# Partition-major layout for the routing slot table: new destination arithmetic in `settle`, and clearing the table through `tab`

A Trainium2 kernel in raw Bass, reviewed for correctness before it was run.

## The reference

~~~python
import numpy as np
import jax
import jax.numpy as jnp
def _softmax(x, axis=-1):
    return jax.nn.softmax(x, axis=axis)
def _gelu(x):
    return jax.nn.gelu(x, approximate=True)
def _silu(x):
    return jax.nn.silu(x)
def _sigmoid(x):
    return jax.nn.sigmoid(x)
def _layernorm(x, axis=-1, eps=1e-05):
    m = jnp.mean(x, axis=axis, keepdims=True)
    v = jnp.var(x, axis=axis, keepdims=True)
    return (x - m) / jnp.sqrt(v + eps)
def _scatter_add(tgt, idx, src, axis=0):
    return tgt.at[idx].add(src)
def _segment_sum(src, seg, n):
    return jax.ops.segment_sum(src, seg, n)
kernel_name = 'mk_prb_d1_jaxref_r4_a04eaa'
def setup_inputs(seed: int=0):
    np.random.seed(seed)
    _w = jnp.asarray
    def _L0_attn_setup():
        import jax, jax.numpy as jnp
        import numpy as np
        B, L, E, H, WINDOW = (4, 256, 256, 16, 4)
        D = E // H
        SCALING = D ** (-0.5)
        def _get_relative_embeddings(emb, length):
            pad_length = max(length - (WINDOW + 1), 0)
            if pad_length > 0:
                emb = jnp.pad(emb, ((0, 0), (pad_length, pad_length), (0, 0)))
            start = max(WINDOW + 1 - length, 0)
            return emb[:, start:start + 2 * length - 1]
        def _rel_to_abs(x):
            bh, length, _ = x.shape
            x = jnp.pad(x, ((0, 0), (0, 0), (0, 1)))
            xf = x.reshape(bh, length * 2 * length)
            xf = jnp.pad(xf, ((0, 0), (0, length - 1)))
            xfin = xf.reshape(bh, length + 1, 2 * length - 1)
            return xfin[:, :length, length - 1:]
        def _abs_to_rel(x):
            bh, length, _ = x.shape
            x = jnp.pad(x, ((0, 0), (0, 0), (0, length - 1)))
            xf = x.reshape(bh, length * (2 * length - 1))
            xf = jnp.pad(xf, ((0, 0), (length, 0)))
            xfin = xf.reshape(bh, length, 2 * length)
            return xfin[:, :, 1:]
        key = jax.random.key(seed)
        ks = jax.random.split(key, 12)
        s = E ** (-0.5)
        return {'hidden_states': jax.random.normal(ks[0], (B, L, E), dtype=jnp.float32), 'Wq': jax.random.normal(ks[1], (E, E), dtype=jnp.float32) * s, 'bq': jnp.zeros((E,), dtype=jnp.float32), 'Wk': jax.random.normal(ks[2], (E, E), dtype=jnp.float32) * s, 'bk': jnp.zeros((E,), dtype=jnp.float32), 'Wv': jax.random.normal(ks[3], (E, E), dtype=jnp.float32) * s, 'bv': jnp.zeros((E,), dtype=jnp.float32), 'Wo': jax.random.normal(ks[4], (E, E), dtype=jnp.float32) * s, 'bo': jnp.zeros((E,), dtype=jnp.float32), 'emb_rel_k': jax.random.normal(ks[5], (1, 2 * WINDOW + 1, D), dtype=jnp.float32) * SCALING, 'emb_rel_v': jax.random.normal(ks[6], (1, 2 * WINDOW + 1, D), dtype=jnp.float32) * SCALING}
    _L0_attn_in = _L0_attn_setup()
    def _L0_ffn_setup():
        import jax, jax.numpy as jnp
        import numpy as np
        HIDDEN = 256
        FFN = 1024
        NUM_EXPERTS = 8
        TOP_K = 2
        BATCH, SEQ = (2, 512)
        key = jax.random.key(seed)
        ks = jax.random.split(key, 6)
        s_h = 1.0 / np.sqrt(HIDDEN)
        s_f = 1.0 / np.sqrt(FFN)
        return {'hidden_states': jax.random.normal(ks[0], (BATCH, SEQ, HIDDEN), jnp.float32), 'gate_w': jax.random.uniform(ks[1], (HIDDEN, NUM_EXPERTS), jnp.float32, -s_h, s_h), 'gate_b': jax.random.uniform(ks[2], (NUM_EXPERTS,), jnp.float32, -s_h, s_h), 'w1': jax.random.uniform(ks[3], (NUM_EXPERTS, HIDDEN, FFN), jnp.float32, -s_h, s_h), 'w3': jax.random.uniform(ks[4], (NUM_EXPERTS, HIDDEN, FFN), jnp.float32, -s_h, s_h), 'w2': jax.random.uniform(ks[5], (NUM_EXPERTS, FFN, HIDDEN), jnp.float32, -s_f, s_f)}
    _L0_ffn_in = _L0_ffn_setup()
    _d = {'L0_attn_hidden_states': _L0_attn_in['hidden_states'], 'L0_attn_Wq': _L0_attn_in['Wq'], 'L0_attn_bq': _L0_attn_in['bq'], 'L0_attn_Wk': _L0_attn_in['Wk'], 'L0_attn_bk': _L0_attn_in['bk'], 'L0_attn_Wv': _L0_attn_in['Wv'], 'L0_attn_bv': _L0_attn_in['bv'], 'L0_attn_Wo': _L0_attn_in['Wo'], 'L0_attn_bo': _L0_attn_in['bo'], 'L0_attn_emb_rel_k': _L0_attn_in['emb_rel_k'], 'L0_attn_emb_rel_v': _L0_attn_in['emb_rel_v'], 'L0_ffn_gate_w': _L0_ffn_in['gate_w'], 'L0_ffn_gate_b': _L0_ffn_in['gate_b'], 'L0_ffn_w1': _L0_ffn_in['w1'], 'L0_ffn_w3': _L0_ffn_in['w3'], 'L0_ffn_w2': _L0_ffn_in['w2']}
    _x0 = _d['L0_attn_hidden_states']
    _d['L0_attn_hidden_states'] = jax.random.normal(jax.random.fold_in(jax.random.key(seed), 1), (4, 1024, 256), dtype=_x0.dtype)
    del _x0
    return _d
def reference(L0_attn_hidden_states, L0_attn_Wq, L0_attn_bq, L0_attn_Wk, L0_attn_bk, L0_attn_Wv, L0_attn_bv, L0_attn_Wo, L0_attn_bo, L0_attn_emb_rel_k, L0_attn_emb_rel_v, L0_ffn_gate_w, L0_ffn_gate_b, L0_ffn_w1, L0_ffn_w3, L0_ffn_w2):
    def _L0_attn_ref(hidden_states, Wq, bq, Wk, bk, Wv, bv, Wo, bo, emb_rel_k, emb_rel_v):
        import jax, jax.numpy as jnp
        import numpy as np
        B, L, E, H, WINDOW = (4, 256, 256, 16, 4)
        D = E // H
        SCALING = D ** (-0.5)
        def _get_relative_embeddings(emb, length):
            pad_length = max(length - (WINDOW + 1), 0)
            if pad_length > 0:
                emb = jnp.pad(emb, ((0, 0), (pad_length, pad_length), (0, 0)))
            start = max(WINDOW + 1 - length, 0)
            return emb[:, start:start + 2 * length - 1]
        def _rel_to_abs(x):
            bh, length, _ = x.shape
            x = jnp.pad(x, ((0, 0), (0, 0), (0, 1)))
            xf = x.reshape(bh, length * 2 * length)
            xf = jnp.pad(xf, ((0, 0), (0, length - 1)))
            xfin = xf.reshape(bh, length + 1, 2 * length - 1)
            return xfin[:, :length, length - 1:]
        def _abs_to_rel(x):
            bh, length, _ = x.shape
            x = jnp.pad(x, ((0, 0), (0, 0), (0, length - 1)))
            xf = x.reshape(bh, length * (2 * length - 1))
            xf = jnp.pad(xf, ((0, 0), (length, 0)))
            xfin = xf.reshape(bh, length, 2 * length)
            return xfin[:, :, 1:]
        bsz, tgt_len, _ = hidden_states.shape
        def shape(t):
            return t.reshape(bsz, tgt_len, H, D).transpose(0, 2, 1, 3).reshape(bsz * H, tgt_len, D)
        q = shape((hidden_states @ Wq + bq) * SCALING)
        k = shape(hidden_states @ Wk + bk)
        v = shape(hidden_states @ Wv + bv)
        src_len = k.shape[1]
        attn_weights = jnp.einsum('btd,bsd->bts', q, k)
        rel_k = _get_relative_embeddings(emb_rel_k, src_len)
        rel_logits = jnp.einsum('btd,md->btm', q, rel_k[0])
        attn_weights = attn_weights + _rel_to_abs(rel_logits)
        attn_probs = jax.nn.softmax(attn_weights, axis=-1)
        attn_output = jnp.einsum('bts,bsd->btd', attn_probs, v)
        rel_v = _get_relative_embeddings(emb_rel_v, src_len)
        rel_weights = _abs_to_rel(attn_probs)
        attn_output = attn_output + jnp.einsum('btm,md->btd', rel_weights, rel_v[0])
        out = attn_output.reshape(bsz, H, tgt_len, D).transpose(0, 2, 1, 3).reshape(bsz, tgt_len, E)
        return out @ Wo + bo
    def _L0_ffn_ref(hidden_states, gate_w, gate_b, w1, w3, w2):
        import jax, jax.numpy as jnp
        import numpy as np
        HIDDEN = 256
        FFN = 1024
        NUM_EXPERTS = 8
        TOP_K = 2
        BATCH, SEQ = (2, 512)
        B, S, D = hidden_states.shape
        T = B * S
        x = hidden_states.reshape(T, D)
        logits = x @ gate_w + gate_b
        probs = jax.nn.softmax(logits.astype(jnp.float32), axis=-1)
        top_w, top_idx = jax.lax.top_k(probs, TOP_K)
        top_w = top_w / jnp.sum(top_w, axis=-1, keepdims=True)
        combine = jnp.zeros((T, NUM_EXPERTS), jnp.float32)
        combine = combine.at[jnp.arange(T)[:, None], top_idx].set(top_w)
        combine = combine.astype(x.dtype)
        h = jax.nn.silu(jnp.einsum('td,edf->tef', x, w1)) * jnp.einsum('td,edf->tef', x, w3)
        out_e = jnp.einsum('tef,efd->ted', h, w2)
        out = jnp.einsum('ted,te->td', out_e, combine)
        return out.reshape(B, S, D)
    x = L0_attn_hidden_states
    xn = _layernorm(x, axis=-1)
    x = x + _L0_attn_ref(xn, L0_attn_Wq, L0_attn_bq, L0_attn_Wk, L0_attn_bk, L0_attn_Wv, L0_attn_bv, L0_attn_Wo, L0_attn_bo, L0_attn_emb_rel_k, L0_attn_emb_rel_v) + _L0_ffn_ref(xn, L0_ffn_gate_w, L0_ffn_gate_b, L0_ffn_w1, L0_ffn_w3, L0_ffn_w2)
    return x
_drawn_inputs = setup_inputs
def setup_inputs(seed=0):
    import zlib
    import numpy as np
    out = dict(_drawn_inputs(seed))
    spreads = {'L0_attn_bq': (0.0, 0.8),
     'L0_attn_bk': (0.0, 0.8),
     'L0_attn_bv': (0.0, 0.1),
     'L0_attn_bo': (0.0, 0.1)}
    factors = {'L0_attn_emb_rel_k': 8.0, 'L0_attn_emb_rel_v': 8.0, 'L0_ffn_gate_b': 3.805}
    for name, (base, spread) in spreads.items():
        noise = np.random.default_rng([zlib.crc32(name.encode()), seed]).standard_normal(out[name].shape)
        drawn = base * np.exp(spread * noise) if base else spread * noise
        out[name] = jnp.asarray(drawn.astype(out[name].dtype))
    for name, factor in factors.items():
        out[name] = (out[name] * factor).astype(out[name].dtype)
    return out
~~~

## The kernel before

This version passed the check below.

Parts that the change does not touch are left out, as marked.

~~~python
import concourse.bass as bass
from concourse import mybir
from contextlib import ExitStack
F32 = mybir.dt.float32
BF16 = mybir.dt.bfloat16
F16 = mybir.dt.float16
ALU = mybir.AluOpType
ACT = mybir.ActivationFunctionType
AX = mybir.AxisListType
P = 128
NB, L, E = 4, 1024, 256
H, D = 16, 16
T = NB * L
NT = T // P
TB = L // P
KC = E // P
CH = 512
NC = T // CH
CT = CH // P
W = 4
NM = 2 * W + 1
HG = 4
NG = NB * H // HG
VW = 32
PARTS = 2
Q_PARTS = (0, 0, 1)
K_PARTS = (1, 0, 0)
ROWS = len(Q_PARTS) * D
MROWS = 2
SIDE = P // 2
STACK = SIDE + MROWS
ONE = 2.0 ** 15
SPREAD = 4.0
REACH = 2.0 ** 27 / SPREAD ** 2
BW = P + 2 * W
X = 8
F = 1024
FC = F // P
TS = 2 * P
XE = E + 4
NS = 2 * T // TS + X - 1
FAR = -1e30
LOW = -3e38
HIDE = L + (TB - 1) * P
EPS = 1e-5
ST = TS // P
NPC = 4
XUP, WUP, TINY = 2.0 ** 11, 2.0 ** 14, 1e-30
# ... lines 49 to 51 left out
def scratch(nc):
    def dram(name, shape, dt):
        return nc.dram_tensor(name, shape, dt, kind="Internal").ap()
# ... lines 55 to 64 left out
def held_over(nc, ctx, stacks):
    def sb(name, shape, dt=F32):
        return ctx.enter_context(nc.sbuf_tensor(name, shape, dt))
    def sem(name):
        return ctx.enter_context(nc.semaphore(name))
# ... lines 70 to 93 left out
def stacks_in(nc, ctx):
    def sems(name):
        return [ctx.enter_context(nc.semaphore(f"{name}{i}")) for i in range(2)]
    return dict(
        qs=ctx.enter_context(nc.sbuf_tensor("qs", [P, 2, HG, L], F16)),
        ks=ctx.enter_context(nc.sbuf_tensor("ks", [P, 2, HG, L], F16)),
        in1=sems("in1_"), in2=sems("in2_"))
def stores_out(nc, ctx, held):
    def sem(name):
        return ctx.enter_context(nc.semaphore(name))
# ... lines 104 to 123 left out
def norm_and_project(nc, c, dr, x, Wq, bq, Wk, bk, Wv, bv, rel_k, gate_w, gate_b, band, logits, size, w1, w3, wsum, stacks, stores, held):
    with ExitStack() as ctx:
        def sb(name, shape, dt=F32):
            return ctx.enter_context(nc.sbuf_tensor("a_" + name, shape, dt))
        def ps(name, shape, dt=F32):
            return ctx.enter_context(nc.psum_tensor("a_" + name, shape, dt))
        def sem(name):
            return ctx.enter_context(nc.semaphore("a_" + name))
# ... lines 132 to 174 left out
        N_LOAD = 3 + 2 + 2 + 1 + 8 + 2
        RELW = NM * H
        RG = RELW + X
# ... lines 178 to 180 left out
        with nc.Block() as block:
            @block.sync
            def _(sp):
# ... lines 184 to 186 left out
                for i, src in enumerate((bq, bk)):
                    sp.dma_start(bcol[:, i, :], src.rearrange("(k p) -> p k", p=P),
                                 allow_slow_non_contiguous=True).then_inc(w_in, 16)
                    sp.dma_start(brow[:, i, :], src.rearrange("(o e) -> o e", o=1).broadcast_to([P, E])).then_inc(w_in, 16)
                sp.dma_start(bvb[:], bv.rearrange("(o e) -> o e", o=1).broadcast_to([P, E])).then_inc(w_in, 16)
                for h in range(8):
                    sp.dma_start(relk[h * D:(h + 1) * D, :], rel_k[0].rearrange("m d -> d m"),
                                 allow_slow_non_contiguous=True).then_inc(w_in, 16)
                sp.dma_start(gw[:], gate_w.rearrange("(k p) e -> p k e", p=P)).then_inc(w_in, 16)
                sp.dma_start(gb[:], gate_b.rearrange("(o e) -> o e", o=1).broadcast_to([P, X])).then_inc(w_in, 16)
                sp.wait_ge(const_ok, 1)
                for a in (dr["k"], dr["v"]):
# ... lines 199 to 206 left out
                def put_part(n, b, u, p):
                    sp.wait_ge(part_ok[p], n + 1)
                    for a, parts in enumerate((dr["sq"], dr["sk"])):
                        for k in range(KC):
                            rows = parts[p, b, 2 * k:2 * k + 2, :, :, u * CH:(u + 1) * CH].rearrange("g h d c -> (g h d) c")
                            sp.dma_start(rows, part[p][:, a * KC + k, :]).then_inc(st_part[p], 16)
                def chunk(n, u, b):
                    put_xn_next(n)
# ... lines 215 to 253 left out
            def _(dve):
                def normed(n):
                    STEPS = 4
# ... lines 257 to 311 left out
                def sizes():
# ... lines 313 to 333 left out
                    then(nc.vector.tensor_scalar(size[:, 2:3], size[:, 2:3], REACH, 1.0, ALU.mult, ALU.min))
                    nc.vector.tensor_scalar(size[:, 2:3], size[:, 2:3], float(D) ** -0.5, None, ALU.mult).then_inc(most_ok, 1)
                normed(0)
                sizes()
# ... lines 338 to 460 left out
class Route:
    def __init__(self, nc, ctx, logits, dst, meta, spare, table, iota_e, slot_expert):
        def sb(name, shape, dt=F32):
            return ctx.enter_context(nc.sbuf_tensor("r_" + name, shape, dt))
        def sem(name):
            return ctx.enter_context(nc.semaphore("r_" + name))
# ... lines 467 to 477 left out
        self.eq, self.cand = self.scan[:, 0], self.scan[:, 1]
        self.first = sb("first", [P, 2, NT])
        self.hot = sb("hot", [P, 2, NT, X])
        self.rest = sb("rest", [P, NT, X])
# ... lines 482 to 486 left out
        self.over = sb("over", [P, X, T // TS])
        self.slots = sb("slots", [P, X])
        self.ends = sb("ends", [P, 2, X])
        self.start = sb("start", [P, X])
        self.place = sb("place", [P, NT, X])
        self.pick = sb("pick", [P, 2, NT, X])
        self.where = sb("where", [P, 2, NT])
        self.past = sb("past", [P, NS, X])
        self.made, self.chain, self.gap_ok, self.eg_ok = sem("made"), sem("chain"), sem("gap_ok"), sem("eg_ok")
        self.chosen_ok, self.count_ok, self.dst_ok = sem("chosen_ok"), sem("count_ok"), sem("dst_ok")
        self.steps = 0
    CONST = 9
    def constants(self, pool):
# ... lines 500 to 513 left out
        then(nc.gpsimd.tensor_copy(self.meta[:, :, 0], self.iota_t[:, 0:NT]))
        then(nc.gpsimd.tensor_copy(self.spare[:], self.iota_t[:, NT:NT + 1]))
        assert count[0] == self.CONST
    def gates(self, act):
# ... lines 518 to 527 left out
    def choose(self, dve):
        nc = self.nc
        iota_e, first, hot, rest, scan, ends = self.iota_e, self.first, self.hot, self.rest, self.scan, self.ends
        place, meta, eg, m, slot_expert = self.place, self.meta, self.eg, self.m, self.slot_expert
        def then(ins):
# ... lines 533 to 535 left out
        def over_x(a):
            return a.rearrange("p (n o) -> p n o", o=1).broadcast_to([P, NT, X])
        def over_n(a):
            return a.rearrange("p (o e) -> p o e", o=1).broadcast_to([P, NT, X])
        dve.wait_ge(self.made, self.CONST)
        then(nc.vector.tensor_scalar(self.iota_k[:], self.iota_i[:, 0:T // TS], float(TS), None, ALU.mult))
        for k, src in ((0, self.logits), (1, rest)):
            then(nc.vector.tensor_reduce(m[:, k, :], src[:], AX.X, ALU.max))
            then(nc.vector.tensor_tensor(self.eq, src[:], over_x(m[:, k, :]), ALU.is_equal))
            then(nc.vector.scalar_tensor_tensor(out=self.cand, in0=self.eq, scalar=-float(X), in1=over_n(iota_e[:]),
                                                op0=ALU.mult, op1=ALU.add))
            then(nc.vector.tensor_reduce(first[:, k, :], self.cand, AX.X, ALU.min))
            then(nc.vector.tensor_scalar_add(first[:, k, :], first[:, k, :], float(X)))
            then(nc.vector.tensor_tensor(hot[:, k], over_n(iota_e[:]), over_x(first[:, k, :]), ALU.is_equal))
            if k == 0:
                then(nc.vector.scalar_tensor_tensor(out=rest[:], in0=hot[:, 0], scalar=FAR, in1=self.logits[:],
# ... lines 552 to 554 left out
    def settle(self, dve):
        nc = self.nc
        iota_e, first, hot, rest, scan, ends = self.iota_e, self.first, self.hot, self.rest, self.scan, self.ends
        place, meta, eg, m, slot_expert = self.place, self.meta, self.eg, self.m, self.slot_expert
        def then(ins):
            self.steps += 1
            ins.then_inc(self.chain, 1)
        def over_x(a):
            return a.rearrange("p (n o) -> p n o", o=1).broadcast_to([P, NT, X])
        def over_n(a):
            return a.rearrange("p (o e) -> p o e", o=1).broadcast_to([P, NT, X])
        KMAX = T // TS
        dve.wait_ge(self.eg_ok, 1)
        then(nc.vector.tensor_scalar_add(self.sg[:], eg[:], 1.0))
        yield
        then(nc.vector.tensor_copy(meta[:, :, 3], first[:, 0, :]))
        yield
        then(nc.vector.reciprocal(rest[:, :, 0], self.sg[:]))
        yield
        then(nc.vector.tensor_tensor(meta[:, :, 1], eg[:], rest[:, :, 0], ALU.mult))
        yield
        then(nc.vector.tensor_tensor(meta[:, :, 2], rest[:, :, 0], meta[:, :, 1], ALU.subtract))
        yield
        dve.wait_ge(self.count_ok, 1)
        total = self.counts[:, 1]
        then(nc.vector.tensor_copy(scan[:, 0], total))
        yield
        a, step = 0, 1
        while step < NT:
            then(nc.vector.tensor_copy(scan[:, 1 - a, 0:step, :], scan[:, a, 0:step, :]))
            yield
            then(nc.vector.tensor_tensor(scan[:, 1 - a, step:, :], scan[:, a, step:, :], scan[:, a, 0:NT - step, :], ALU.add))
            yield
            a, step = 1 - a, 2 * step
        then(nc.vector.tensor_tensor(self.over[:], scan[:, a, NT - 1, :].rearrange("p (e o) -> p e o", o=1).broadcast_to([P, X, KMAX]),
                                     self.iota_k[:].rearrange("p (o k) -> p o k", o=1).broadcast_to([P, X, KMAX]), ALU.is_gt))
        yield
        then(nc.vector.tensor_reduce(self.slots[:], self.over[:], AX.X, ALU.add))
        yield
        then(nc.vector.tensor_copy(ends[:, 0, :], self.slots[:]))
        yield
        b, step = 0, 1
        while step < X:
            then(nc.vector.tensor_copy(ends[:, 1 - b, 0:step], ends[:, b, 0:step]))
            yield
            then(nc.vector.tensor_tensor(ends[:, 1 - b, step:], ends[:, b, step:], ends[:, b, 0:X - step], ALU.add))
            yield
            b, step = 1 - b, 2 * step
        then(nc.vector.tensor_tensor(self.start[:], ends[:, b, :], self.slots[:], ALU.subtract))
        yield
        then(nc.vector.tensor_scalar(self.start[:], self.start[:], float(TS), None, ALU.mult))
        yield
        then(nc.vector.tensor_tensor(place[:], scan[:, a], total, ALU.subtract))
        yield
        then(nc.vector.tensor_tensor(place[:], place[:], self.counts[:, 0], ALU.add))
        yield
        then(nc.vector.tensor_tensor(place[:], place[:], over_n(self.start[:]), ALU.add))
        yield
        for k in range(2):
            then(nc.vector.tensor_tensor(self.pick[:, k], hot[:, k], place[:], ALU.mult))
            yield
            then(nc.vector.tensor_reduce(self.where[:, k, :], self.pick[:, k], AX.X, ALU.add))
            yield
        then(nc.vector.tensor_tensor(self.past[:], self.iota_s[:].rearrange("p (s o) -> p s o", o=1).broadcast_to([P, NS, X]),
                                     ends[:, b, :].rearrange("p (o e) -> p o e", o=1).broadcast_to([P, NS, X]), ALU.is_ge))
        yield
        then(nc.vector.tensor_reduce(slot_expert[:], self.past[:], AX.X, ALU.add))
        yield
        then(nc.vector.tensor_scalar_min(slot_expert[:], slot_expert[:], float(X - 1)))
        yield
        then(nc.vector.tensor_copy(self.table[:], slot_expert[0:1, :]))
        yield
        nc.vector.tensor_copy(self.dst[:], self.where[:].rearrange("p k n -> p n k")).then_inc(self.dst_ok, 1)
def attention(nc, c, dr, stacks, stores, held, band, bmax, neg, oa, logits, dst, meta, spare, table, iota_e, slot_expert, wsum, w1, w3, w2, Wo, bo, rel_v):
    XS = 2 * TB * HG
    X1 = TB * HG
    FOLDS = 4
    MLEAD = 9
    AHEAD = 46
    LEADS = [AHEAD - XS] + [min(12 + 2 * (g - 1), 20) for g in range(1, NG)]
    TURN0, TURN1 = 22, 59
    HALF = X1 // 2
    FIRST_ROWS = 2 * MROWS * HG
    COUNT_AT, SETTLE_AT = 1, 2
    NEAR_AT, BATCH = 4, 3
    B1, B2, BP = 2, 3, 4
    SUMS = 5
    SPREAD_AT = 26
    N_SUMS = -(-(NT + ST) // SUMS)
    with ExitStack() as ctx:
        def sb(name, shape, dt=F32):
            return ctx.enter_context(nc.sbuf_tensor("t_" + name, shape, dt))
        def ps(name, shape, dt=F32):
            return ctx.enter_context(nc.psum_tensor("t_" + name, shape, dt))
        def sem(name):
            return ctx.enter_context(nc.semaphore("t_" + name))
        def sems(name):
            return [sem(f"{name}{i}") for i in range(2)]
        qs, ks, in1, in2 = stacks["qs"], stacks["ks"], stacks["in1"], stacks["in2"]
        lows, highs = slice(0, ROWS), slice(SIDE, STACK + ROWS)
        vx = sb("vx", [P, 2, TB, HG * VW])
        vv = held["area"][:, 0].rearrange("p (u i v) -> p u i v", u=2, v=HG * D)
        pr = sb("pr", [P, BP, HG, CH])
        mx = sb("mx", [P, HG, TB])
        seen = held["area"][:, 3].bitcast(BF16).rearrange("p (u l) -> p u l", u=2)
        mparts = sb("mparts", [P, 4, HG, TB], F16)
        mt = sb("mt", [2 * HG * TB, P], F16)
        ot = sb("ot", [P, CH])
        zero = sb("zero", [P, ST, XE])
        tab, token, tab_in, token_ok = (held[n] for n in ("tab", "token", "tab_in", "token_ok"))
        CHUNK = 8 * ST
        qw = stores["vrow"][:, 0:2, :]
        kw = held["kw"]
        dot = sb("dot", [P, 2, NM * H])
        sent, zero_ok, zero_out = sem("sent"), sem("zero_ok"), sem("zero_out")
        sums_out = sem("sums_out")
        win_in = sems("win_in")
        mul_ok, sum_ok, band_ok, fold_ok = sem("mul_ok"), sem("sum_ok"), sem("band_ok"), sem("fold_ok")
        tail_ok, share_ok = sem("tail_ok"), sem("share_ok")
        s1 = ps("s1", [P, B1, L])
        s2 = ps("s2", [P, B2, CH])
        po = ps("po", [P, CH])
        vin, pad_ok, vx_ok = sems("vin"), sem("pad_ok"), sem("vx_ok")
        zeros_ok = sem("zeros_ok")
        s1_ok, mx_ok, chain, mparts_ok, mt_ps_ok, mt_ok, m_in = (
            sem("s1_ok"), sem("mx_ok"), sem("chain"), sem("mparts_ok"), sem("mt_ps_ok"), sem("mt_ok"), sem("m_in"))
        s2_ok, exp_ok, pv_ok, ot_ok, otT_ok, oa_ok = (
            sem("s2_ok"), sem("exp_ok"), sem("pv_ok"), sem("ot_ok"), sem("otT_ok"), sem("oa_ok"))
        N_STACK = 2 * ROWS // D
        ws, wh, wl, xr, xh, xl, up, down = (held[n] for n in ("ws", "wh", "wl", "xr", "xh", "xl", "up", "down"))
        x_in, ws_in, xt_ps, xt_ok, xl_ok, wh_ok, wl_ok = (
            held[n] for n in ("x_in", "ws_in", "xt_ps", "xt_ok", "xl_ok", "wh_ok", "wl_ok"))
        w2s, w_in = held["w2s"], held["w_in"]
        ones = sb("ones", [2 * X, P])
        diag = sb("diag", [2 * X, 2 * X])
        wmax = sb("wmax", [2 * X, 1])
        bound = sb("bound", [P, 2, X])
# ... lines 692 to 696 left out
        W_TURN, B_TURN, X_TURN = 6, 14, 24
# ... lines 698 to 719 left out
        def tile_of(n):
            return n // CT % HG, n // HALF * CT + n % CT
        def far_pieces(tile, half):
            pieces = []
            for r in range(2):
                first = tile * P + r * SIDE - W
                a, b = max(first, half * CH), min(first + SIDE + 2 * W, half * CH + CH)
                if a < b:
                    pieces.append((r, a - half * CH, b - a, a - (tile * P - W)))
            return pieces
        route = Route(nc, ctx, logits, dst, meta, spare, table, iota_e, slot_expert)
        with nc.Block() as block:
            @block.sync
            def _(sp):
                def load1(g, u):
                    load_stack(sp, dr, stacks, g, u, 0, in1)
                def load_values(b, gg, u):
                    sp.dma_start(vv[:, u], vd[b, gg]).then_inc(vin[u], 16)
                def load2(g, b, gg, u):
                    load_values(b, gg, u)
                    load_stack(sp, dr, stacks, g, u, STACK, in2)
                def half_maximum(u, half):
                    sp.wait_ge(mt_ok, half + 1)
                    for j in range(MROWS):
                        for h in range(HG):
                            row = (j * HG + h) * TB + half * CT
                            sp.dma_start(qs[SIDE + j:SIDE + j + 1, u, h, half * CH:(half + 1) * CH].rearrange("o (i t) -> o i t", t=P),
                                         mt[row:row + CT, :]).then_inc(m_in, 16)
                def maximum(g, u):
                    sp.wait_ge(mt_ok, g + 2)
                    for j in range(MROWS):
                        sp.dma_start(qs[SIDE + j:SIDE + j + 1, u].rearrange("o h (i t) -> o (h i) t", t=P),
                                     mt[j * X1:(j + 1) * X1, :]).then_inc(m_in, 16)
                zeros = dr["slots"].rearrange("(r i p) f -> i p r f", p=P, i=ST)
                load_stack(sp, dr, stacks, 0, 0, STACK, in2)
                load_stack(sp, dr, stacks, 1, 1, 0, in1)
                sp.wait_ge(stores["st_v"], 16 * NC)
                for p in range(PARTS):
                    sp.wait_ge(stores["st_part"][p], 16 * 2 * KC * NC)
                load_values(0, 0, 0)
                half_maximum(0, 0)
                load2(1, 0, 1, 1)
                def step(g, b2, g2, u, more1=True, more2=True):
                    maximum(g + 1, 1 - u)
                    if more1:
                        sp.wait_ge(s1_ok, X1 * (g + 2))
                        load1(g + 3, 1 - u)
                    if more2:
                        sp.wait_ge(pv_ok, 2 * TB * (g + 1))
                        load2(g + 2, b2, g2, u)
                sp.wait_ge(s1_ok, X1)
                load1(2, 0)
                half_maximum(0, 1)
                step(0, 0, 2, 0)
                sp.wait_ge(zero_ok, 2)
                for i in range(ST):
                    sp.dma_start(zeros[i], zero[:, i:i + 1, E:XE].broadcast_to([P, NS, XE - E])).then_inc(zero_out, 16)
                sp.dma_start(dr["xn"][T:T + ST * P].rearrange("(i p) e -> p i e", p=P), zero[:, :, 0:E]).then_inc(zero_out, 16)
                step(1, 0, 3, 1)
                sums = dr["moe"].rearrange("(n p) e -> p n e", p=P)
                for r in range(NB - 2):
                    for v in range(4):
                        step(4 * r + 2 + v, r + 1, v, v % 2)
                        piece = slice((4 * r + v) * SUMS, min((4 * r + v + 1) * SUMS, NT + ST))
                        if piece.start < NT + ST:
                            sp.dma_start(sums[:, piece], zero[:, 0:1, 0:E].broadcast_to(
                                [P, piece.stop - piece.start, E])).then_inc(sums_out, 16)
                step(10, 3, 0, 0)
                step(11, 3, 1, 1)
                step(12, 3, 2, 0)
                step(13, 3, 3, 1, more1=False)
                step(14, 0, 0, 0, more1=False, more2=False)
                sp.wait_ge(sums_out, 16 * N_SUMS)
                def expert(s):
                    return sp.value_load(table[0:1, s:s + 1], min_val=0, max_val=X - 1)
                def load_split(s, m):
                    sp.dma_start(ws[:, m], (w1, w3)[m][expert(s)].rearrange("(k p) f -> p k f", p=P)).then_inc(ws_in[m], 16)
                def load_second(s):
                    sp.dma_start(w2s[:, s], w2[expert(s)].rearrange("(k p) f -> p k f", p=P)).then_inc(w_in[s], 16)
                sp.wait_ge(band_ok, NT)
                load_split(0, 0)
                load_split(0, 1)
                sp.wait_ge(sent, 32 * NT)
                slots_v = dr["slots"].rearrange("(n p) f -> p n f", p=P)
                for i, part in enumerate((slice(0, CHUNK), slice(CHUNK, NS * ST))):
                    sp.dma_start(tab[:, part], slots_v[:, part]).then_inc(tab_in[i], 16)
                sp.wait_ge(mx_ok, NG * X1)
                sp.wait_ge(vx_ok, NG)
                load_second(0)
                load_second(1)
                c_in, rv = held["c_in"], held["rv"]
                sp.dma_start(held["wo"], Wo.rearrange("(k p) e -> p k e", p=P)).then_inc(c_in, 16)
                sp.dma_start(held["bob"], bo.rearrange("(o e) -> o e", o=1).broadcast_to([P, E])).then_inc(c_in, 16)
                for m in range(NM):
                    r = m % (P // H) * H
                    sp.dma_start(rv[r:r + H, m // (P // H), :], rel_v[0, m:m + 1, :].broadcast_to([H, D])).then_inc(c_in, 16)
                for m in range(2):
                    sp.wait_ge(wl_ok, NPC * (m + 1))
                    load_split(1, m)
            @block.gpsimd
            def _(pool):
                nc.gpsimd.memset(vx[:], 0.0).then_inc(pad_ok, 1)
                pool.wait_ge(pad_ok, 1)
                nc.gpsimd.memset(vx[:].rearrange("p u i (h v) -> p (u i h) v", v=VW)[:, :, D:D + 1], 1.0).then_inc(pad_ok, 1)
                route.constants(pool)
                nc.gpsimd.memset(zero[:], 0.0).then_inc(zero_ok, 1)
                pool.wait_ge(zero_ok, 1)
                nc.gpsimd.tensor_copy(zero[:, 0, E:E + 1], spare[:])
                nc.gpsimd.tensor_scalar(zero[:, 1, E:E + 1], spare[:], float(P), None, ALU.add).then_inc(zero_ok, 1)
                def products(t, u, k):
                    pool.wait_ge(win_in[u], 32 * (k + 1))
                    held = kw[:, u, :].rearrange("p (m e) -> p m e", m=NM)
                    nc.gpsimd.tensor_tensor(held, held, qw[:, u:u + 1, :].broadcast_to([P, NM, E]), ALU.mult).then_inc(mul_ok, 1)
                def fold(t, u):
                    terms = kw[:, u, :].rearrange("p (q d) -> p q d", d=D)
                    pool.wait_ge(mul_ok, t + 1)
                    for f in range(FOLDS):
                        w = D >> (f + 1)
                        if f < FOLDS - 1:
                            nc.gpsimd.tensor_tensor(terms[:, :, 0:w], terms[:, :, 0:w], terms[:, :, w:2 * w],
                                                    ALU.add).then_inc(fold_ok, 1)
                            pool.wait_ge(fold_ok, (FOLDS - 1) * t + f + 1)
                        else:
                            nc.gpsimd.tensor_tensor(dot[:, u, :].rearrange("p (q o) -> p q o", o=1), terms[:, :, 0:w],
                                                    terms[:, :, w:2 * w], ALU.add).then_inc(sum_ok, 1)
                    pool.wait_ge(sum_ok, t + 1)
                def add_to_band(t, u):
                    scores = band[:, t, :, :].rearrange("p m h -> p (m h)")
                    nc.gpsimd.tensor_tensor(scores, scores, dot[:, u, :], ALU.add).then_inc(band_ok, 1)
                    pool.wait_ge(band_ok, t + 1)
                def send(t):
                    if t == 0:
                        pool.wait_ge(zero_out, 16 * (ST + 1))
                    for k in range(2):
                        nc.gpsimd.indirect_dma_start(
                            out=dr["slots"], out_offset=bass.IndirectOffsetOnAxis(ap=dst[:, t, k:k + 1], axis=0),
                            in_=meta[:, t, :], in_offset=None).then_inc(sent, 16)
                pool.wait_ge(stores["st_rows"], 32 * NC)
                pool.wait_ge(stores["st_v"], 16 * NC)
                for t in range(2):
                    load_window(pool, dr, t, qw[:, t, :], kw[:, t, :], win_in[t])
                pool.wait_ge(route.dst_ok, 1)
                for t in range(NT):
                    if t % BATCH == 0:
                        pool.wait_ge(mparts_ok, NEAR_AT + 2 + t // BATCH)
                    products(t, t % 2, t // 2)
                    fold(t, t % 2)
                    if t < NT - 2:
                        load_window(pool, dr, t + 2, qw[:, t % 2, :], kw[:, t % 2, :], win_in[t % 2])
                    add_to_band(t, t % 2)
                    if t % BATCH == BATCH - 1 or t == NT - 1:
                        for r in range(t // BATCH * BATCH, t + 1):
                            send(r)
                for i, part in enumerate((slice(0, CHUNK), slice(CHUNK, NS * ST))):
                    pool.wait_ge(tab_in[i], 16)
                    nc.gpsimd.tensor_copy(token[:, part], tab[:, part, 0]).then_inc(token_ok, 1)
                    pool.wait_ge(token_ok, i + 1)
                    if i == 0:
                        for n in range(2):
                            gather_rows(nc, dr, xr, token, x_in, n, n)
# ... lines 880 to 882 left out
                for n in range(2 * NPC):
                    m, k, cols = n // NPC, n % NPC // 2, slice(n % 2 * (F // 2), (n % 2 + 1) * (F // 2))
                    pool.wait_ge(ws_in[m], 16)
                    nc.gpsimd.tensor_scalar(wh[:, 0, m, k, cols], ws[:, m, k, cols], up[:, m, 0:1], None, ALU.mult).then_inc(wh_ok, 1)
            @block.tensor
            def _(pe):
                def pass1(at):
                    tile, half = at // 2, at % 2
                    g, u, buf = tile // X1, tile // X1 % 2, tile % B1
                    h, i = tile_of(tile % X1)
                    if half == 0:
                        if tile % X1 == 0:
                            pe.wait_ge(in1[u], 16 * N_STACK * (g // 2 + 1))
                        for behind in (g - 1, g):
                            if behind >= 0 and tile == rows_tile(behind):
                                pe.wait_ge(mt_ok, behind + 2)
                        after(pe, mx_ok, tile - B1 + 1)
                    last = nc.tensor.matmul(s1[:, buf, half * CH:(half + 1) * CH], qs[lows, u, h, i * P:(i + 1) * P],
                                            ks[lows, u, h, half * CH:(half + 1) * CH], start=True, stop=True, tile_position=(0, 0))
# ... lines 902 to 936 left out
                def maximum_rows(g):
                    tile = rows_tile(g)
                    buf = tile % B1
                    pe.wait_ge(mparts_ok, g + 2)
                    pe.wait_ge(mx_ok, tile - B1 + 1)
                    last = nc.tensor.transpose(s1[:, buf, 0:P // 2].bitcast(F16), mparts[:].rearrange("p j h i -> p (j h i)"),
                                               c["ident16"][:])
# ... lines 944 to 1005 left out
            def _(dve):
                CHAIN = 2
                neg_v = neg[:].rearrange("p (b i) (g h) -> p b g h i", i=TB, h=HG)
                settling = route.settle(dve)
                def maxima(b, v):
                    g, u = NG // NB * b + v, v % 2
                    def parts(s, before):
                        def link(ins, k):
                            ins.then_inc(chain, 1)
                            dve.wait_ge(chain, before * CHAIN + k)
                        link(nc.vector.tensor_scalar(mparts[:, 0, :, s], mx[:, :, s], -1.0 / ONE, None, ALU.mult), 1)
                        link(nc.vector.scalar_tensor_tensor(out=mparts[:, 1, :, s], in0=mx[:, :, s], scalar=-1.0 / ONE, in1=mparts[:, 0, :, s],
                                                            op0=ALU.mult, op1=ALU.subtract), 2)
# ... lines 1019 to 1050 left out
                def set_up():
# ... lines 1052 to 1069 left out
                    nc.vector.tensor_scalar(down[:], slot_bound[:], 1.0 / (WUP * XUP), None, ALU.mult)
                    nc.vector.tensor_scalar(up[:], up[:], WUP, None, ALU.mult).then_inc(up_ok, 1)
                    dve.wait_ge(up_ok, 1)
                def take_share(tiles, heads):
# ... lines 1074 to 1086 left out
                dve.wait_ge(xt_ps, 1)
                nc.vector.tensor_scalar(xh[:, 0].rearrange("p k t -> p (k t)"), s1[:, 1, 0:CH], XUP, None, ALU.mult).then_inc(xt_ok, 1)
                dve.wait_ge(xt_ok, 1)
                nc.vector.scalar_tensor_tensor(out=xl[:, 0].rearrange("p k t -> p (k t)"), in0=s1[:, 1, 0:CH], scalar=XUP,
# ... lines 1091 to 1108 left out
            def _(act):
# ... lines 1110 to 1125 left out
                def keep_maximum(g):
# ... lines 1127 to 1131 left out
                    nc.scalar.copy(mt[:], s1[0:2 * X1, buf, 0:P // 2].bitcast(F16)).then_inc(mt_ok, 1)
                def exps(b, v, before=None):
                    g, u = NG // NB * b + v, v % 2
                    for n in range(XS):
# ... lines 1136 to 1178 left out
def finish_and_experts(nc, c, dr, held, x, Wo, bo, rel_v, band, oa, w1, w3, w2, table, slot_expert, out):
    with ExitStack() as ctx:
        def sb(name, shape, dt=F32):
            return ctx.enter_context(nc.sbuf_tensor("e_" + name, shape, dt))
        def ps(name, shape, dt=F32):
            return ctx.enter_context(nc.psum_tensor("e_" + name, shape, dt))
        def sem(name):
            return ctx.enter_context(nc.semaphore("e_" + name))
        def sems(name):
            return [sem(f"{name}{i}") for i in range(2)]
        LAG = 2
        PA = 3
        SPLITS = ((0,), (1,), (2,), (3,), (4, 5), (6,), (7,), ())
# ... lines 1192 to 1207 left out
        TSLOTS = NT
# ... lines 1209 to 1239 left out
        def windows(n):
            v = dr["v"][0:T, :].rearrange("(n p) e -> n p e", p=P)[n]
            return bass.AP(v.tensor, v.offset, [[E, P], [1, NM * E]])
        def slots(eng, body):
            for s in range(NS):
                body(s, s % 2, s // 2, tiles=s <= TSLOTS)
# ... lines 1246 to 1251 left out
        with nc.Block() as block:
# ... lines 1253 to 1276 left out
            def _(pool):
                def put(s, u, k):
# ... lines 1279 to 1282 left out
                    for i in range(ST):
                        nc.gpsimd.indirect_dma_start(
                            out=dr["moe"], out_offset=bass.IndirectOffsetOnAxis(ap=token[:, s * ST + i:s * ST + i + 1], axis=0),
                            in_=y[:, u, i, :], in_offset=None, compute_op=ALU.add).then_inc(y_out[u], 16)
                def add_rows(t, u, k):
                    pool.wait_ge(res_ok, t + 1)
                    pool.wait_ge(y_out[u], 32 * (k + 1))
                    nc.gpsimd.indirect_dma_start(
                        out=dr["moe"], out_offset=bass.IndirectOffsetOnAxis(ap=rows_at[:, t:t + 1], axis=0),
                        in_=res[:, u, :], in_offset=None, compute_op=ALU.add).then_inc(r_out, 16)
                def load_tile(t, u):
                    pool.dma_start(vs[:, u].rearrange("p m e -> p (m e)"), windows(t)).then_inc(v_in[u], 16)
# ... lines 1295 to 1458 left out
            def _(dve):
                STEPS = 7
# ... lines 1461 to 1471 left out
                def window_sum(t, j, part):
                    dve.wait_ge(prod_ok, t + 1)
                    cols = slice(part * P, (part + 1) * P)
                    link(nc.vector.tensor_reduce(o1[:, cols], prod[:, j, :, cols].rearrange("p m e -> p e m"), AX.X, ALU.add))
                def rows(t, j):
                    linked(t, 5)
                    link(nc.vector.tensor_tensor(o2[:].rearrange("p (h d) -> p h d", d=D), o1[:].rearrange("p (h d) -> p h d", d=D),
# ... lines 1479 to 1503 left out
                def gates():
                    for i in range(2):
                        dve.wait_ge(tab_in[i], 16)
                    nc.vector.tensor_tensor(
                        mine.rearrange("p (s i) -> p s i", i=ST), tab[:, :, 3].rearrange("p (s i) -> p s i", i=ST),
                        slot_expert[:].rearrange("p (s o) -> p s o", o=1).broadcast_to([P, NS, ST]), ALU.is_equal).then_inc(row_ok, 1)
                    dve.wait_ge(row_ok, 1)
                    nc.vector.tensor_tensor(mine, mine, tab[:, :, 2], ALU.mult).then_inc(row_ok, 1)
                    dve.wait_ge(row_ok, 2)
                    nc.vector.tensor_tensor(gate, mine, tab[:, :, 1], ALU.add).then_inc(gate_ok, 1)
                def relative_rows():
                    dve.wait_ge(set_ok, 2)
# ... lines 1516 to 1542 left out
def constants(nc, c):
    with ExitStack() as ctx:
        made = ctx.enter_context(nc.semaphore("const_made"))
# ... lines 1546 to 1577 left out
def build(nc, x, Wq, bq, Wk, bk, Wv, bv, Wo, bo, rel_k, rel_v, gate_w, gate_b, w1, w3, w2, out, stages=9):
    with ExitStack() as ctx:
        def sb(name, shape, dt=F32):
            return ctx.enter_context(nc.sbuf_tensor(name, shape, dt))
# ... lines 1582 to 1598 left out
        with ExitStack() as early:
            def sb_early(name, shape, dt=F32):
                return early.enter_context(nc.sbuf_tensor(name, shape, dt))
# ... lines 1602 to 1614 left out
_INS = ['L0_attn_hidden_states', 'L0_attn_Wq', 'L0_attn_bq', 'L0_attn_Wk', 'L0_attn_bk', 'L0_attn_Wv', 'L0_attn_bv',
        'L0_attn_Wo', 'L0_attn_bo', 'L0_attn_emb_rel_k', 'L0_attn_emb_rel_v', 'L0_ffn_gate_w', 'L0_ffn_gate_b',
        'L0_ffn_w1', 'L0_ffn_w3', 'L0_ffn_w2']
def kernel(**inputs):
# ... lines 1619 to 1623 left out
    for name in _INS:
        a = _np.ascontiguousarray(inputs[name])
        arrays[f"in_{name}_dram"] = a
        args.append(nc.dram_tensor(f"in_{name}_dram", a.shape, mybir.dt.from_np(a.dtype), kind="ExternalInput").ap())
    args.append(nc.dram_tensor("out_0_dram", (NB, L, E), F32, kind="ExternalOutput").ap())
# ... lines 1629 to 1632 left out
~~~

## The change

The slot table in DRAM is re-laid so that each partition's `NS * ST` entries are contiguous, and clearing and reloading it become long runs per partition instead of many 16-byte pieces. `settle` turns each slot position `w = 128 * tile + p` into the row `p * rows + tile`, taking the tile by rounding a centred quotient with a large added constant. Pool prepares the empty table in `tab` (zeros plus spare row numbers), and one DMA writes it out in place of two strided broadcasts. The later reload uses the same `(p n) f -> p n f` view, so the consumers of `tab` and `token` stay as they were.

~~~diff
--- before.py
+++ after.py
@@ -623,8 +623,20 @@
         then(nc.vector.tensor_scalar_min(slot_expert[:], slot_expert[:], float(X - 1)))
         yield
         then(nc.vector.tensor_copy(self.table[:], slot_expert[0:1, :]))
         yield
+        tile, rows = self.first, NS * ST
+        then(nc.vector.tensor_scalar(tile[:], self.where[:], (1 - P) / 2, 1.0 / P, ALU.add, ALU.mult))
+        yield
+        then(nc.vector.tensor_scalar(tile[:], tile[:], 2.0 ** 23, None, ALU.add))
+        yield
+        then(nc.vector.tensor_scalar(tile[:], tile[:], -2.0 ** 23, None, ALU.add))
+        yield
+        then(nc.vector.tensor_scalar(self.where[:], self.where[:], float(rows), None, ALU.mult))
+        yield
+        then(nc.vector.scalar_tensor_tensor(out=self.where[:], in0=tile[:], scalar=1.0 - P * rows, in1=self.where[:],
+                                            op0=ALU.mult, op1=ALU.add))
+        yield
         nc.vector.tensor_copy(self.dst[:], self.where[:].rearrange("p k n -> p n k")).then_inc(self.dst_ok, 1)
 def attention(nc, c, dr, stacks, stores, held, band, bmax, neg, oa, logits, dst, meta, spare, table, iota_e, slot_expert, wsum, w1, w3, w2, Wo, bo, rel_v):
     XS = 2 * TB * HG
     X1 = TB * HG
@@ -666,9 +678,9 @@
         qw = stores["vrow"][:, 0:2, :]
         kw = held["kw"]
         dot = sb("dot", [P, 2, NM * H])
         sent, zero_ok, zero_out = sem("sent"), sem("zero_ok"), sem("zero_out")
-        sums_out = sem("sums_out")
+        sums_out, empty_ok = sem("sums_out"), sem("empty_ok")
         win_in = sems("win_in")
         mul_ok, sum_ok, band_ok, fold_ok = sem("mul_ok"), sem("sum_ok"), sem("band_ok"), sem("fold_ok")
         tail_ok, share_ok = sem("tail_ok"), sem("share_ok")
         s1 = ps("s1", [P, B1, L])
@@ -749,9 +761,9 @@
                     sp.wait_ge(mt_ok, g + 2)
                     for j in range(MROWS):
                         sp.dma_start(qs[SIDE + j:SIDE + j + 1, u].rearrange("o h (i t) -> o (h i) t", t=P),
                                      mt[j * X1:(j + 1) * X1, :]).then_inc(m_in, 16)
-                zeros = dr["slots"].rearrange("(r i p) f -> i p r f", p=P, i=ST)
+                slots_v = dr["slots"].rearrange("(p n) f -> p n f", p=P)
                 load_stack(sp, dr, stacks, 0, 0, STACK, in2)
                 load_stack(sp, dr, stacks, 1, 1, 0, in1)
                 sp.wait_ge(stores["st_v"], 16 * NC)
                 for p in range(PARTS):
@@ -771,10 +783,10 @@
                 load1(2, 0)
                 half_maximum(0, 1)
                 step(0, 0, 2, 0)
                 sp.wait_ge(zero_ok, 2)
-                for i in range(ST):
-                    sp.dma_start(zeros[i], zero[:, i:i + 1, E:XE].broadcast_to([P, NS, XE - E])).then_inc(zero_out, 16)
+                sp.wait_ge(empty_ok, 3)
+                sp.dma_start(slots_v, tab).then_inc(zero_out, 16)
                 sp.dma_start(dr["xn"][T:T + ST * P].rearrange("(i p) e -> p i e", p=P), zero[:, :, 0:E]).then_inc(zero_out, 16)
                 step(1, 0, 3, 1)
                 sums = dr["moe"].rearrange("(n p) e -> p n e", p=P)
                 for r in range(NB - 2):
@@ -799,9 +811,8 @@
                 sp.wait_ge(band_ok, NT)
                 load_split(0, 0)
                 load_split(0, 1)
                 sp.wait_ge(sent, 32 * NT)
-                slots_v = dr["slots"].rearrange("(n p) f -> p n f", p=P)
                 for i, part in enumerate((slice(0, CHUNK), slice(CHUNK, NS * ST))):
                     sp.dma_start(tab[:, part], slots_v[:, part]).then_inc(tab_in[i], 16)
                 sp.wait_ge(mx_ok, NG * X1)
                 sp.wait_ge(vx_ok, NG)
@@ -848,14 +859,19 @@
                     nc.gpsimd.tensor_tensor(scores, scores, dot[:, u, :], ALU.add).then_inc(band_ok, 1)
                     pool.wait_ge(band_ok, t + 1)
                 def send(t):
                     if t == 0:
-                        pool.wait_ge(zero_out, 16 * (ST + 1))
+                        pool.wait_ge(zero_out, 32)
                     for k in range(2):
                         nc.gpsimd.indirect_dma_start(
                             out=dr["slots"], out_offset=bass.IndirectOffsetOnAxis(ap=dst[:, t, k:k + 1], axis=0),
                             in_=meta[:, t, :], in_offset=None).then_inc(sent, 16)
                 pool.wait_ge(stores["st_rows"], 32 * NC)
+                nc.gpsimd.memset(tab, 0.0).then_inc(empty_ok, 1)
+                pool.wait_ge(empty_ok, 1)
+                empty = tab.rearrange("p (s i) f -> p s i f", i=ST)
+                for i in range(ST):
+                    nc.gpsimd.tensor_scalar(empty[:, :, i, 0], spare[:].broadcast_to([P, NS]), float(P * i), None, ALU.add).then_inc(empty_ok, 1)
                 pool.wait_ge(stores["st_v"], 16 * NC)
                 for t in range(2):
                     load_window(pool, dr, t, qw[:, t, :], kw[:, t, :], win_in[t])
                 pool.wait_ge(route.dst_ok, 1)
~~~

## The check

The check is the build for the chip, then a run in the instruction-level simulator with its race detector on. The run must end, and the outputs must be finite and agree with the reference within bounds. The ways it can end:

A. it passes
B. a data race: two accesses to the same memory (SBUF, PSUM or DRAM) that nothing orders, a PSUM bank conflict among them
C. a semaphore race: a wait that different increments can meet, or an increment or clear that is not ordered with a wait and can change what the wait sees
D. deadlock or hang: instructions wait on each other for ever, whether the build finds the cycle, the simulator stops, or the run times out
E. NaN or inf turns up in an output or on the way
F. wrong values: finite, but they differ from the reference by more than the check allows
G. a read of memory that was never written or still holds another tile's data, or an access out of bounds
H. the build refuses the kernel: no space, an operand or instruction that the hardware rules do not allow, or a check of the builder such as low-precision accumulation
I. the chip stops the program with an error

## The review, before the run

Sizes: NS = 39, ST = 2, rows = 78, and the table has 9984 rows of four floats.

**Layout.** Store and reload share `slots_v = dr["slots"].rearrange("(p n) f -> p n f", p=P)`. Position `w = 128n + p` must become row `78p + n = 78w - 9983n`. The code uses `float(rows)` and `1.0 - P * rows`, which is the right formula. The largest product is 78 * 9983 = 778674, exact in fp32.

**Clearing.** Pool does the memset, waits `empty_ok` 1, then writes two disjoint column sets, bringing `empty_ok` to 3. SP waits 3 before `sp.dma_start(slots_v, tab)`. The values match the old ones: T + p and T + 128 + p in field 0, zeros elsewhere. `spare[:].broadcast_to([P, NS])` matches the output shape.

**Counts.** `zero_out` now receives 16 for the table and 16 for the spare rows of `xn`. `pool.wait_ge(zero_out, 32)` is the full sum, so scatters follow the clear. The reload of `tab` waits `sent` at 32 * NT. Those increments come after Pool's `zero_out` wait, so the DMA that read `tab` has finished.

**Reuse and progress.** `first` becomes scratch after `meta[:, :, 3]` has been copied from it, on the same engine. The new steps use `then` and `yield` as their neighbours do. Where the storage of `tab` lies is not shown; the memset follows the `st_rows` wait, and an alias live later would be a race. SP's new wait depends on Pool, which at that point needs only `st_rows` and its own earlier work. No cycle is visible.

**Tile arithmetic (least trusted).** The first step yields `(w - 63.5) / 128 = n + (p - 63.5) / 128`, with a fraction within ±0.496. Rounding that to the nearest integer would give n.

The next steps add `2.0 ** 23` and then `-2.0 ** 23`. Each result is stored to the fp32 tile `first`, and the Trainium skill's "VectorE: DVE Perf Modes" gives fp32 as the engine's compute format. Spacing is 1 only from 2^23 upward; just below, it is 0.5.

For n ≥ 1 the sum is above 2^23 and rounds correctly. For n = 0 and p < 64 the quotient is negative, so the sum falls below 2^23:

- w = 0: 8388608 - 0.496 = 8388607.504, stored as 8388607.5, so tile = -0.5.
- w = 31: quotient -0.254, nearer to -0.5 than to 0, so tile = -0.5.
- w = 32: quotient -0.246, so tile = 0, correct.

Positions 0 to 31 therefore get `78w + 0.5 * 9983 = 78w + 4991.5`, which is `78(w + 64) - 0.5`.

Conversion to nearest even in the copy to `dst` gives row `78(w + 64)`, the rightful row of position w + 64. Truncation gives partition w + 63 of tile 77, in the last slot, whose expert is not 0. Both are in bounds and finite.

These positions are really used: expert 0 has `start` 0 and should receive roughly a thousand tokens. With nearest-even conversion, 32 assignments share rows with 32 others, one of each pair is lost, and rows for w = 0..31 keep spare entries.

A lost expert term is about 0.05 per output element (expert output near 0.1, gate near one half), over 32 rows of 256. The hi/lo weight and input splits suggest bounds far below that. A bias of 1.5 * 2^23 would keep every sum in the unit-spacing range.

**Alternatives.** Colliding scatters come from nearby tiles sent without a wait between them, so a detector that follows actual indirect rows could report a DRAM race first. A check based only on overall norm might tolerate 32 rows.

Chances: A 0.09, B 0.16, C 0.01, D 0.03, E 0.01, F 0.66, G 0.02, H 0.02, I 0.00.

Forecast: F

## The result

The version failed with a data race.

~~~text
RaceCondition: Single-core race (core 0)
WRITE(slot_table) without proper synchronization with prior op WRITE(slot_table) that updates t_sent to 32, but this WRITE only waited on t_sent >= 0. Both are SDMA packets (numbered per (queue, engine) ring, over the whole run, in the order their producers registered them): prior is packet #11 on SWDGE queue 0 (qPoolDynamic) engine 2; current is packet #12 on SWDGE queue 0 (qPoolDynamic) engine 6: different SDMA engines of one queue, and nothing but a waited semaphore orders packets across engines. Remedy: wait the earlier DMA's semaphore before issuing the later one, or keep every packet of  [cut]
Prior Instruction I-1967 :  PL DMACopy out=[dt.float32@slot_table_set:[[4, 9984], [1, 4]]] in=[dt.float32@meta_set:[[128, 128], [1, 4]], dt.int32@dst_set+1:[[64, 128], [1, 1]], R[Pool_last_index_1965]] queue=qPoolDynamic mode=Copy oob_is_err=True cce_op=AluOpType.bypass single_packet=False ant_dge_precooked=False  update:S[t_sent]+=16
Current Instruction I-1970 :  PL DMACopy out=[dt.float32@slot_table_set:[[4, 9984], [1, 4]]] in=[dt.float32@meta_set+4:[[128, 128], [1, 4]], dt.int32@dst_set+2:[[64, 128], [1, 1]], R[Pool_last_index_1968]] queue=qPoolDynamic mode=Copy oob_is_err=True cce_op=AluOpType.bypass single_packet=False ant_dge_precooked=False  update:S[t_sent]+=16
~~~

## The repair

A later version passed the same check. Against the failing version:

~~~diff
--- before.py
+++ after.py
@@ -621,21 +621,21 @@
         then(nc.vector.tensor_reduce(slot_expert[:], self.past[:], AX.X, ALU.add))
         yield
         then(nc.vector.tensor_scalar_min(slot_expert[:], slot_expert[:], float(X - 1)))
         yield
         then(nc.vector.tensor_copy(self.table[:], slot_expert[0:1, :]))
         yield
         tile, rows = self.first, NS * ST
         then(nc.vector.tensor_scalar(tile[:], self.where[:], (1 - P) / 2, 1.0 / P, ALU.add, ALU.mult))
         yield
-        then(nc.vector.tensor_scalar(tile[:], tile[:], 2.0 ** 23, None, ALU.add))
-        yield
-        then(nc.vector.tensor_scalar(tile[:], tile[:], -2.0 ** 23, None, ALU.add))
+        then(nc.vector.tensor_scalar(tile[:], tile[:], 3.0 * 2.0 ** 22, None, ALU.add))
+        yield
+        then(nc.vector.tensor_scalar(tile[:], tile[:], -3.0 * 2.0 ** 22, None, ALU.add))
         yield
         then(nc.vector.tensor_scalar(self.where[:], self.where[:], float(rows), None, ALU.mult))
         yield
         then(nc.vector.scalar_tensor_tensor(out=self.where[:], in0=tile[:], scalar=1.0 - P * rows, in1=self.where[:],
                                             op0=ALU.mult, op1=ALU.add))
         yield
         nc.vector.tensor_copy(self.dst[:], self.where[:].rearrange("p k n -> p n k")).then_inc(self.dst_ok, 1)
 def attention(nc, c, dr, stacks, stores, held, band, bmax, neg, oa, logits, dst, meta, spare, table, iota_e, slot_expert, wsum, w1, w3, w2, Wo, bo, rel_v):
     XS = 2 * TB * HG
~~~

## Why

The fault is in the pair of rounding steps in `settle`: `then(nc.vector.tensor_scalar(tile[:], tile[:], 2.0 ** 23, None, ALU.add))` and the matching subtraction. They are meant to round `(w - 63.5) / 128` to the tile number. This needs a sum whose fp32 spacing is 1, which holds from 2^23 to 2^24. Just below 2^23 the spacing is 0.5.

For positions w = 0 to 63 the quotient is negative, so the sum lies just under 2^23.

- For w = 31 the quotient is about -0.254. The sum 8388607.746 is stored as 8388607.5, so `tile` is -0.5.
- For w = 32 the quotient is about -0.246. The sum goes to 8388608, so `tile` is 0.

Positions 0 to 31 therefore all get `tile` = -0.5. The last step multiplies this by `1.0 - P * rows`, which is -9983. Their destination is 78w + 4991.5, which is 78(w + 64) - 0.5. This is halfway between two integers. Rounded to nearest even it is 78(w + 64), the proper row of position w + 64. Both positions then name one row of `slot_table`.

`place` is counted up tile by tile from the running sum in `scan`. Positions 0 to 31 and 64 to 95 thus come from early tiles, the same one or near ones. `send` issues its scatters with no wait on `sent` between them.

The operands of the message fit. A `dst` row has 64 entries, two per tile, and a `meta` row has 128, four per tile. `dst_set+1` with `meta_set` is t = 0, k = 1, the second scatter, which takes `sent` to 32. `dst_set+2` with `meta_set+4` is t = 1, k = 0. The two packets named are on different SDMA engines, and the later scatter had not waited on `sent`.

Both scatters declare the whole table as output. The version before issued its scatters with the same absence of waits and passed. The detector must therefore follow the rows actually written, and the report means that two scatters hit one row. The result shows no comparison of values.

The repair changes only the constant, to `3.0 * 2.0 ** 22` and its negative. This is 1.5 · 2^23, so every sum lies between 2^23 and 2^24, where the spacing is 1. With a fraction of less than one half either way, `tile` is then exact for every position. The map to 78p + n gives each position its own row. The scatters are still unordered but no longer share bytes, so the repair cures the cause.

The tool's suggested remedy, a wait between the scatters, would probably remove the report. One assignment of each colliding pair would still be overwritten (not run).

The clearing through `tab`, `empty_ok`, the count of 32 on `zero_out` and the moved `slots_v` are the same in the passing version. They have nothing to do with the failure.

The evidence does not show which row collided, or how many collisions there were. Nearest rounding in the copy to `dst` is inferred. Truncation would send these positions to tile 77, where a clash between t = 0 and t = 1 would not be expected.

## On a chip

Yes, it would do harm: two scatters write one table row, so one assignment is lost whichever lands last, and the row meant for the position in 0 to 31 keeps its spare entry. That rests on the code's arithmetic and on the Trainium skill's "DMA: Bandwidth & Descriptors", which says nothing orders DMAs across the 16 engines. The chip's rounding in the copy to `dst` is not shown, but truncation would also give wrong rows.

## The review in hindsight

The review found the cause: the half-unit spacing below 2^23, the affected positions 0 to 31, and the collision with w + 64. The later change of constant agrees with its remark that "A bias of 1.5 * 2^23 would keep every sum in the unit-spacing range". It chose F, and the result was B.

Its remark "so a detector that follows actual indirect rows could report a DRAM race first" was right. What went wrong is the weight: the review left open whether the detector follows actual rows, and gave B only 0.16.

The code narrows that. `send` issues two scatters per tile, and no `wait_ge(sent, ...)` stands between them; the only such wait printed is SP's, for all of them. Each scatter's `out` is the whole of `dr["slots"]`. If the detector judged by the declared output, the version before could not have passed with the same scatters. It therefore judges by the rows written or passes over such scatters altogether, and the message shows that it is the first. Colliding rows written from different engines with no wait between are then reported as a race. Such a report comes from the run itself, before any output is compared.

## What to carry to other kernels

When fp32 rounding is done by adding and subtracting a large constant, test it on negative inputs. A bias of 2^23 leaves half-unit spacing below it, while 1.5 · 2^23 keeps small values of both signs in the unit-spacing range. Where scatters are issued without waits because their indices are meant to be distinct, an index error that makes two equal can show up as a race before it shows up as wrong values. Cure the indices: a wait would leave one of the two entries overwritten.
